# A change to a kernel

A Trainium2 kernel in raw Bass. Each change is traced through the code before it is run; then its result is given, and at the end why.

## The inputs

From the reference program:

~~~python
kernel_name = 'mk_conv_seq_d2_conv_nchw384_r4_aada41'
~~~

The reference program's inputs, by name, type and shape:

~~~text
x: float32 [32, 96, 32, 32]
L0_conv_key_v_input_reduction: float32 [32, 96, 32, 32]
L0_conv_wq: float32 [256, 96]
L0_conv_sq: float32 [256]
L0_conv_bq: float32 [256]
L0_conv_wkv: float32 [32, 96]
L0_conv_skv: float32 [32]
L0_conv_bkv: float32 [32]
L0_conv_wp: float32 [96, 256]
L0_conv_sp: float32 [96]
L0_conv_bp: float32 [96]
L0_conv_w1: float32 [384, 96]
L0_conv_s1: float32 [384]
L0_conv_b1: float32 [384]
L0_conv_wdw: float32 [384, 1, 3, 3]
L0_conv_bdw: float32 [384]
L0_conv_w2: float32 [96, 384]
L0_conv_s2: float32 [96]
L0_conv_b2: float32 [96]
L1_conv_g1: float32 [96]
L1_conv_b1: float32 [96]
L1_conv_Wc: float32 [96, 16, 3, 3]
L1_conv_g2: float32 [96]
L1_conv_b2: float32 [96]
L1_conv_w_fc1: float32 [96, 384]
L1_conv_b_fc1: float32 [384]
L1_conv_w_fc2: float32 [384, 96]
L1_conv_b_fc2: float32 [96]
~~~

## The kernel

This version passes the check below. Parts that the changes do not touch are left out, as marked.

~~~python
import numpy as np
from contextlib import ExitStack
import concourse.bass as bass
from concourse import mybir
F32, F16, BF16 = mybir.dt.float32, mybir.dt.float16, mybir.dt.bfloat16
ALU, ACT, AX = mybir.AluOpType, mybir.ActivationFunctionType, mybir.AxisListType
NIMG, CH, HW = 32, 96, 32
GROUPS, GC = 6, 16
PX, PY = 4, 2
AR, AC = HW // PY, HW // PX
BR, BC = AR + 1, AC + 1
CHUNK = 4
A_COLS, B_COLS = CHUNK * AR * AC, CHUNK * BR * BC
ITERS = 25
EPS = 1e-6
H_SCALE, W_SCALE, NU_SCALE = 2.0 ** 14, 2.0 ** 8, 2.0 ** -4
# ... lines 17 to 22 stand in the diff
        sb = lambda n, s, d=F32: ctx.enter_context(nc.sbuf_tensor("nn_" + n, s, d))
        sem = lambda n: ctx.enter_context(nc.semaphore("nn_" + n))
        wsum = sb("wsum", [128, GROUPS]); wrec = sb("wrec", [128, GROUPS])
        w1 = sb("w1", [128, 2, 2, 2, GROUPS, 128], F16)
        w2 = sb("w2", [128, 2, 2, 2, GROUPS, 128], F16)
        ident = sb("ident", [128, 128], F16)
        blk = sb("blk", [128, 8, GC])
        hf = [sb(f"hf{u}", [128, GROUPS, A_COLS]) for u in (0, 1)]
        wz1 = sb("wz1", [128, 3, GROUPS, 128], F16)
        wz2 = sb("wz2", [128, 3, GROUPS, 128], F16)
        hh = [sb(f"hh{u}", [128, GROUPS, CHUNK, BR, AC], F16) for u in (0, 1)]
        z1 = [sb(f"z1{u}", [128, GROUPS, A_COLS], F16) for u in (0, 1)]
        z2 = [sb(f"z2{u}", [128, GROUPS, CHUNK, BR, AC], F16) for u in (0, 1)]
        zn = sb("zn", [128, 2, GROUPS, CHUNK, BR, BC], F16)
        zn1, zn2 = zn[:, 0], zn[:, 1]
        hl = [sb(f"hl{u}", [128, GROUPS, A_COLS], F16) for u in (0, 1)]
        xs = [sb(f"xs{u}", [128, GROUPS, CHUNK, NB_B]) for u in (0, 1)]
        nh_flat = sb("nh", [128, GROUPS * B_COLS], F16)
        nl_flat = sb("nl", [128, GROUPS * B_COLS], F16)
        nh, nl = (t[:, :].rearrange("p (g i r c) -> p g i r c", g=GROUPS, i=CHUNK, r=BR) for t in (nh_flat, nl_flat))
        taps = lambda t: t.rearrange("p (g c s x) -> p g c s x", g=GROUPS, c=GC, s=4)
# ... lines 44 to 52 stand in the diff
        P1 = [ctx.enter_context(nc.psum_tensor(f"nn_P1{i}", [128, 2, 512], F32)) for i in range(2)]
        P2 = [ctx.enter_context(nc.psum_tensor(f"nn_P2{i}", [128, 512], F32)) for i in range(3)]
        PS = ctx.enter_context(nc.psum_tensor("nn_PS", [128, 512], F32))
        w_loaded, zeroed, w_step = map(sem, ("w_loaded", "zeroed", "w_step"))
        w_placed, w_turned, w_copied, mask_step, id_done, blk_done = map(sem, ("w_placed", "w_turned", "w_copied", "mask_step", "id_done", "blk_done"))
        w_packed = sem("w_packed")
        x_loaded = [sem(f"x_loaded{u}") for u in (0, 1)]
# ... lines 60 to 74 stand in the diff
        hi16 = np.float16(H_SCALE / CH)
        hi, lo = (float(np.array([v, v], np.float16).view(np.float32)[0]) for v in (hi16, H_SCALE / CH - float(hi16)))
        start_hh = lambda e, c: e.memset(hh[c][:, :, :, 0:AR].bitcast(F32), hi)
        start_hl = lambda e, c: e.memset(hl[c][:, :, :].bitcast(F32), lo)
        def start_z1(e, c):
            e.memset(z1[c][0:64, :, :].bitcast(F32), hi)
            return e.memset(z1[c][64:128, :, :].bitcast(F32), lo)
        def start_z2(e, c):
            e.memset(z2[c][0:64, :, :, 1:BR].bitcast(F32), hi)
            return e.memset(z2[c][64:128, :, :, 0:AR].bitcast(F32), hi)
# ... lines 85 to 94 left out
        def _(sp):
            sp.wait_ge(zeroed, 1)
            for g in range(GROUPS):
                sp.dma_start(wraw[0:16, g, :, 0:3, :], Wc[16 * g:16 * g + 16]).then_inc(w_loaded, 16)
            sp.wait_ge(w_loaded, 16 * GROUPS)
# ... lines 100 to 105 left out
            def pack_nu_hi(e, q, s):
                e.wait_ge(nu_hi[q], 2 * s + 2)
                e.dma_start(zn[64:128, :, 2 * q:2 * q + 2].rearrange("p z g i r c -> p z (g i r c)"),
                            nh[64:128, 2 * q:2 * q + 2].rearrange("p g i r c -> p (g i r c)").unsqueeze(1).broadcast_to((64, 2, 2 * B_COLS))).then_inc(nu_packed[q], 16)
                e.dma_start(flat(zn2, q)[0:64, :, 0:B_COLS - BC], flat(nh, q)[64:128, :, BC:B_COLS]).then_inc(nu_packed[q], 16)
# ... lines 111 to 164 stand in the diff
                pair(sp, j, True)
            pair(sp, PAIRS - 1, False)
            for u in (0, 1):
                sp.wait_ge(h_stored[u], 16 * GROUPS * PAIRS)
            for q in range(3):
                sp.wait_ge(h_packed[0][q], 64 * ITERS * PAIRS)
        @block.gpsimd
        def _(pool):
# ... lines 173 to 176 left out
            pool.memset(blk[:, :, :], 1.0 / H_SCALE).then_inc(mask_step, 1)
# ... lines 178 to 182 left out
                               pattern=[[GC, 8], [0, GC]], channel_multiplier=-1).then_inc(blk_done, 1)
            def add(e, c, g, d):
                e.wait_ge(h_raw, 6 * d + g + 1)
# ... lines 186 to 220 stand in the diff
                    e.wait_ge(h_stored[u], 96 * j + 96)
            def first(e, j):
                e.wait_ge(zeroed, 4)
                for c in (0, 1):
                    start_hh(e, c)
                    start_hl(e, c).then_inc(h_init_pool, 1)
# ... lines 227 to 296 stand in the diff
        @block.vector
# ... lines 298 to 305 stand in the diff
            dve.wait_ge(w_loaded, 16 * (GROUPS + PX * PY - 1))
            wf = wraw[:, :, :, :, :].rearrange("p g c s x -> p g (c s x)")
            fl = wraw[:, :, :, :, :].rearrange("p g c s x -> p (g c s x)")
            dve.scalar_tensor_tensor(fl, fl, -1.0, fl, ALU.mult, ALU.max).then_inc(w_step, 1)
            dve.wait_ge(w_step, 1)
            dve.tensor_reduce(wsum[:, :], wf, AX.X, ALU.add).then_inc(w_step, 1)
            dve.wait_ge(w_step, 2)
            dve.tensor_scalar(wsum[:, :], wsum[:, :], EPS, 1.0 / W_SCALE, ALU.max, ALU.mult).then_inc(w_step, 1)
# ... lines 314 to 316 left out
            for g in range(GROUPS):
                dve.tensor_scalar(wf[:, g, :], wf[:, g, :], wrec[:, g:g + 1], None, ALU.mult).then_inc(w_step, 1)
            dve.wait_ge(w_step, 4 + GROUPS)
            fh, fo = (t[:, :, :, :, :].rearrange("p g c s x -> p (g c s x)") for t in (whi, wlo))
            dve.tensor_copy(fh, fl).then_inc(w_step, 1)
            dve.wait_ge(w_step, 5 + GROUPS)
            dve.tensor_tensor(fo, fl, fh, ALU.subtract).then_inc(w_step, 1)
            dve.wait_ge(w_step, 6 + GROUPS)
# ... lines 325 to 345 left out
                dve.tensor_copy(z[0:64, 2, :, :], w[near, 1, 0, 1, :, :]).then_inc(w_packed, 1)
                dve.tensor_copy(z[64:128, 2, :, :], w[near, 1, 1, 1, :, :]).then_inc(w_packed, 1)
# ... lines 348 to 434 stand in the diff
                for c in (0, 1):
# ... lines 436 to 450 stand in the diff
        @block.tensor
        def _(pe):
# ... lines 453 to 474 left out
            def reconstruct_near(u, k, out):
# ... lines 476 to 481 left out
                mm.then_inc(recon, 1)
            def correlate(k):
                for a in (0, 1):
                    for wp, dp in PASSES:
                        pe.matmul(P2[k % 3][:, :], w2[:, wp, a, 0, k, :], (nh, nl)[dp][:, k, :, 1 - a:1 - a + AR, 1:BC],
                                  start=(a, wp, dp) == (0, 0, 0), stop=False)
            def correlate_near(k):
                for a in (0, 1):
                    pe.matmul(P2[k % 3][:, :], wz2[:, a, k, :], zn1[:, k, :, 1 - a:1 - a + AR, 0:AC], start=False, stop=False)
                pe.matmul(P2[k % 3][:, :], wz2[:, 2, k, :], zn2[:, k, :, 0:AR, 0:AC], start=False, stop=True).then_inc(ratio, 1)
# ... lines 492 to 535 stand in the diff
MQ, HID = HEADS * KD, 4 * CH
PIX = HW * HW
HALF = PIX // 2
TAPS = 9
def attention_block(nc, x_in, wq, sq, bq, wkv, skv, bkv, wp, sp_, bp, w1, s1, b1, wdw, bdw, w2, s2, b2, g1, be1, x2_dram, xn_dram):
    ctx = ExitStack()
    with ctx:
        sb = lambda n, s, d=F32: ctx.enter_context(nc.sbuf_tensor("at_" + n, s, d))
# ... lines 544 to 550 left out
        s_xb = ctx.enter_context(nc.semaphore("at_xb"))
# ... lines 552 to 578 left out
        s_nd = ctx.enter_context(nc.semaphore("at_nd"))
        s_nl = ctx.enter_context(nc.semaphore("at_nl"))
# ... lines 581 to 602 left out
        s_xm = ctx.enter_context(nc.semaphore("at_xm"))
        s_xsum = ctx.enter_context(nc.semaphore("at_xsum"))
        s_nt = ctx.enter_context(nc.semaphore("at_nt"))
        s_nr = ctx.enter_context(nc.semaphore("at_nr"))
# ... lines 607 to 648 left out
        xm = [sb(f"xm{i}", [CH, HALF]) for i in (0, 1)]
        nd = sb("nd", [CH, HALF]); nl = sb("nl", [CH, HALF]); ny = sb("ny", [CH, HALF]); nt = sb("nt", [CH, HALF]); nr = sb("nr", [CH, HALF])
        xb = [sb(f"xb{p}", [CH, PX, PY, BR, BC]) for p in (0, 1)]
# ... lines 652 to 722 left out
        def _(e):
# ... lines 724 to 734 left out
            def step(e, i, p, t, conv, att, before):
                o = 1 - p; a = i + 1; ta = t + p
                first = isinstance(i, int) and i < 0
# ... lines 738 to 768 left out
                if att:
                    for h in (0, 1):
# ... lines 771 to 774 left out
                        e.tensor_tensor(inner(xp[o][1]), x1[o][:, HALF * h:HALF * h + HALF].rearrange("p (r c) -> p r c", c=HW),
                                        inner(xp[o][0]), ALU.subtract).then_inc(s_x1_lo, 1)
            images(e, step, lambda e: None)
        @block.scalar
        def _(e):
            e.preload_act_table_set("natural_log_exp_and_others")
            e.wait_ge(s_start, 1)
            def step(e, i, p, t, conv, att, before):
                o = 1 - p; a = i + 1; ta = t + p
                first = isinstance(i, int) and i < 0
                def relu(h, m):
                    u = 3 * h + m
                    e.wait_ge(s_conv, 6 * i + u + 1)
# ... lines 788 to 794 stand in the diff
                    if n == 1:
                        e.wait_ge(s_var, H + 1)
                        e.activation(vl[:, :], PL[0][0:CH, :], ACT.Ln, bias=eps_c[:, :]).then_inc(s_vl, 1)
# ... lines 798 to 805 stand in the diff
                    e.wait_ge(s_q, 4 * a + v + 1)
                    if not first or v >= 2:
                        e.wait_ge(s_e_lo, 4 * a + v - 1)
                    e.activation(e32[v % 2][:, :], PB[:, v % 2, :], ACT.Exp).then_inc(s_e32, 1)
                    e.wait_ge(s_e32, 4 * a + v + 1)
                    if not first:
                        e.wait_ge(s_at, 4 * a + v - 3)
                    e.activation(e16[0][:, v, :], e32[v % 2][:, :], ACT.Copy).then_inc(s_e_hi, 1)
                def s_inv(v):
# ... lines 815 to 817 left out
                    e.activation(sl[:, :], PA[:, 0, :], ACT.Ln).then_inc(s_s_l, 1)
# ... lines 819 to 821 left out
                    e.activation(sy[v % 2][:, :], sl[:, :], ACT.Exp, scale=-1.0).then_inc(s_s_y, 1)
                def a_hi(v):
# ... lines 824 to 826 left out
                    e.activation(a16[0][:, v, :], a32[v % 2][:, :], ACT.Copy).then_inc(s_a_hi, 1)
                H = 2 * i if conv else None
                if att:
# ... lines 830 to 832 left out
                    e.activation(x16[0][:, :], x32[o][:, :], ACT.Copy).then_inc(s_x_hi, 1)
                if conv: relu(0, 0)
                if att:
                    e.wait_ge(s_kcopy, a + 1)
                    if not first:
                        e.wait_ge(s_kt_psum, a)
                    e.activation(kk[0:32, :], PA[0:32, :, :].rearrange("p a b -> p (a b)"), ACT.Exp, bias=nkmax[:, :], accum_out=ksum[:, :]).then_inc(s_kexp, 1)
                    for r in (0, 1):
# ... lines 841 to 847 stand in the diff
                if conv: relu(0, 2)
# ... lines 849 to 855 stand in the diff
                if conv: relu(1, 2); norm(H, 1)
                if att:
                    a_hi(3)
                    for h in (0, 1):
                        e.wait_ge(s_x1, 2 * a + h + 1)
                        if not first and not (isinstance(i, int) and i < 1):
                            e.wait_ge(s_conv, 6 * (a - 1))
                        e.activation(xp[o][0][0:CH, 1 + 16 * h:17 + 16 * h, 1:HW + 1],
# ... lines 864 to 870 stand in the diff
                    if n == 1:
                        e.wait_ge(s_var, H + 1)
                        e.activation(vl[:, :], PL[0][0:CH, :], ACT.Ln, bias=eps_c[:, :]).then_inc(s_vl, 1)
# ... lines 874 to 890 stand in the diff
                last = e.memset(bd[h][:, :], 0.0)
            e.memset(mean_w[:, :], 1.0 / CH); e.memset(sum_w[:, :], 1.0 / X_SCALE)
# ... lines 893 to 897 left out
            for t_, c in [(wq_r[:, m, 0:CH], sq_c[:, m:m + 1]) for m in (0, 1)] + [(wkv_r[:, 0:CH], skv_c[:, :])] + \
                    [(w1_r[:, m, 0:CH], s1_c[:, m:m + 1]) for m in range(3)] + [(wp_r[:, :], sp_c[:, :]), (w2_r[:, :], s2_c[:, :])]:
                e.tensor_scalar(t_, t_, c, None, ALU.mult).then_inc(s_w_scaled, 1)
            e.wait_ge(s_w_scaled, 8)
            for q, (src, rows, k, hi, lo) in enumerate(turns):
                def tap(z):
# ... lines 904 to 906 left out
                    e.tensor_scalar(stage[z % 4][:, :], w1_r[:, m, :], wdw_c[:, m, t:t + 1], None, ALU.mult).then_inc(s_tap, 1)
# ... lines 908 to 918 left out
            def x2_make(H, o_or_p, h):
                e.wait_ge(s_mlp, H + 1)
                e.scalar_tensor_tensor(x2[h][:, :], PL[0][0:CH, :], b2_c[:, :], x1[o_or_p][:, HALF * h:HALF * h + HALF], ALU.add, ALU.add).then_inc(s_x2, 1)
            def norm_scale(H):
                e.wait_ge(s_vy, H + 1)
                e.scalar_tensor_tensor(va[:, :], PL[0][0:CH, :], 1e-6, vy[:, :], ALU.add, ALU.mult).then_inc(s_va, 1)
                e.wait_ge(s_va, H + 1)
                e.tensor_tensor(vb[:, :], va[:, :], vy[:, :], ALU.mult).then_inc(s_vb, 1)
                e.wait_ge(s_vb, H + 1)
                e.scalar_tensor_tensor(vr[:, :], vb[:, :], 3.0, vy[:, :], ALU.subtract, ALU.mult).then_inc(s_vr, 1)
                e.wait_ge(s_vr, H + 1)
                e.scalar_tensor_tensor(va[:, :], PL[1][0:CH, :], -0.5, vr[:, :], ALU.mult, ALU.mult).then_inc(s_xnorm, 1)
                e.wait_ge(s_xnorm, H + 1)
                e.tensor_scalar(vb[:, :], va[:, :], g1_c[:, :], be1_c[:, :], ALU.mult, ALU.add).then_inc(s_xaff, 1)
                e.wait_ge(s_xaff, H + 1)
            def norm_floor(H, h):
                e.tensor_scalar(xm[h][:, :], vb[:, :], EPS, None, ALU.max).then_inc(s_xm, 1)
            def sum_clamp(H):
                e.wait_ge(s_xsum, H + 1)
# ... lines 938 to 947 stand in the diff
                    for lo, xs_ in ((True, slice(0, 3)), (False, slice(3, 4))):
                        if lo:
                            w = lambda t_: v(t_).rearrange("c r (k x) -> c x r k", x=4)[:, 1:4]
                            out = xb[p][:, 0:3, y, r0:r0 + 8, 1:9]
# ... lines 952 to 958 stand in the diff
                def hidden_hi(h, m):
                    u = 3 * h + m
                    e.wait_ge(s_hd, 6 * i + u + 1)
                    if before:
                        e.wait_ge(s_mlp, 2 * i + h - 1)
                    e.tensor_copy(hd16[0][:, u, :], hd32[u % 2][:, :]).then_inc(s_hd_hi, 1)
                def q_max(r):
                    e.wait_ge(s_qt, 2 * a + r + 1)
                    if not first:
                        e.wait_ge(s_q_spread, 2 * a)
                    e.tensor_reduce(qm[:, 4 * r:4 * r + 4, :].rearrange("p t h -> p (t h)"), PBf.rearrange("p (g k) -> p g k", k=KD), AX.X, ALU.max).then_inc(s_q_max, 1)
                def s_newton(v):
                    e.wait_ge(s_s_y, 4 * a + v + 1)
                    e.tensor_tensor(st[:, :], PA[:, 0, :], sy[v % 2][:, :], ALU.mult).then_inc(s_s_t, 1)
                    e.wait_ge(s_s_t, 4 * a + v + 1)
                    e.scalar_tensor_tensor(sr[:, :], st[:, :], 2.0, sy[v % 2][:, :], ALU.subtract, ALU.mult, reverse0=True).then_inc(s_s_r, 1)
# ... lines 975 to 1048 left out
        def _(e):
# ... lines 1050 to 1073 left out
            def step(e, i, p, t, conv, att, before):
                o = 1 - p; a = i + 1
                first = isinstance(i, int) and i < 0
# ... lines 1077 to 1164 left out
def token_mlp(nc, x2_dram, h_dram, g2, be2, wf1, bf1, wf2, bf2, out):
    ctx = ExitStack()
    with ctx:
        sb = lambda n, s, d=F32: ctx.enter_context(nc.sbuf_tensor("ml_" + n, s, d))
# ... lines 1169 to 1227 left out
        def _(e):
# ... lines 1229 to 1241 left out
            def norm(b, p, early):
                if not (isinstance(b, int) and b == B - 1):
                    load(b + 1, 1 - p, isinstance(b, int) and b == 0)
# ... lines 1245 to 1254 left out
        def _(e):
# ... lines 1256 to 1258 left out
            def norm(b, p, early):
                for u in range(UNITS):
                    e.wait_ge(s_yn_hi, UNITS * b + u + 1)
                    if not early:
                        e.wait_ge(s_fc1, 3 * (UNITS * (b - 2) + u) + 3)
                    e.tensor_tensor(y16[1][:, p, u, :], yn[u % 2][:, :], y16[0][:, p, u, :], ALU.subtract).then_inc(s_yn_lo, 1)
# ... lines 1265 to 1274 left out
        def _(e):
            e.wait_ge(s_ready, 1)
            def norm(b, p, early):
# ... lines 1278 to 1324 left out
        def _(e):
# ... lines 1326 to 1340 left out
            def norm(b, p, early):
                for v in (0, 1):
                    i = 2 * p + v
                    e.wait_ge(s_hn, 4 * b + 2 * v + 2)
                    e.wait_ge(s_x_loaded[i], 8 * (b - p) + 16)
                    if not early:
                        e.wait_ge(s_out, UNITS * (b - 2) + 2 * v + 2)
                    e.tensor_tensor(yt[i][:, :], hn[v][:, :], xt[i][:, :], ALU.add).then_inc(s_y, 1)
                for u in range(UNITS):
                    n = UNITS * b + u
                    e.wait_ge(s_vy, n + 1)
                    e.scalar_tensor_tensor(va[:, :], PV[u % 2][0:CH, :], 1e-5, vy[u % 2][:, :], ALU.add, ALU.mult).then_inc(s_va, 1)
                    e.wait_ge(s_va, n + 1)
                    e.tensor_tensor(vb[:, :], va[:, :], vy[u % 2][:, :], ALU.mult).then_inc(s_vb, 1)
                    e.wait_ge(s_vb, n + 1)
                    e.scalar_tensor_tensor(vr[:, :], vb[:, :], 3.0, vy[u % 2][:, :], ALU.subtract, ALU.mult).then_inc(s_vr, 1)
                    e.wait_ge(s_vr, n + 1)
                    if not (isinstance(b, int) and b == 0 and u < 2):
                        e.wait_ge(s_yn_lo, n - 1)
                    e.scalar_tensor_tensor(yn[u % 2][:, :], PX_[u % 2][0:CH, :], -0.5, vr[:, :], ALU.mult, ALU.mult).then_inc(s_yn, 1)
                    e.wait_ge(s_yn, n + 1)
# ... lines 1362 to 1379 left out
        def _(e):
# ... lines 1381 to 1386 left out
            def norm(b, p, early):
                def variance(u):
                    n = UNITS * b + u
                    e.wait_ge(s_sqr, n + 1)
                    if not (isinstance(b, int) and b == 0 and u < 2):
                        e.wait_ge(s_va, n - 1)
                    e.matmul(PV[u % 2][0:CH, :], mean_w[:, :], sqr[u % 2][:, :], start=True, stop=True).then_inc(s_var, 1)
                for u in range(UNITS):
                    n = UNITS * b + u
                    if u % 2 == 0:
                        e.wait_ge(s_y, 2 * b + u // 2 + 1)
                    if not (isinstance(b, int) and b == 0 and u < 2):
                        e.wait_ge(s_yn, n - 1)
                    e.matmul(PX_[u % 2][0:CH, :], centre[:, :], yt[2 * p + u // 2][:, HALF * (u % 2):HALF * (u % 2) + HALF], start=True, stop=True).then_inc(s_centred, 1)
                    if u % 2 == 1:
                        variance(u - 1); variance(u)
# ... lines 1403 to 1445 left out
~~~

## The check

Each version is built for the chip and then run in the instruction-level simulator with its race detector on. The run must end, and the outputs must be finite and agree with the reference within bounds. A version can fail by a data race, a semaphore race, a deadlock, NaN or inf, wrong values, a read of memory that it has not written, or a refusal by the build. The simulator fills memory that was never written with NaN and refuses most reads of bytes that still belong to an earlier tile. The race detector takes semaphore waits and drains, with what follows from them, as order. Queue order serves between TensorE's matmuls and transposes, except in the row-tile case below; on another engine it does not order a compute instruction's write after an earlier compute instruction's read, whatever the distance. It also counts as data races, when nothing orders them, two engines on one PSUM bank and 32-partition quadrant, reads included; two matmuls from different row tiles of one tiling mode into one bank and quadrant; and two Pool instructions in which different Q7 cores both read or both write the same 16 partitions, the cores being counted from each operand's start partition. A wait on an engine's compute instruction covers its earlier compute instructions. Most reads of SBUF or PSUM bytes last written under another tensor's name are refused, padding included.

## Change 1, to the kernel above

~~~diff
--- before.py
+++ after.py
@@ -17,6 +17,7 @@
 X_SCALE = H_SCALE * W_SCALE * NU_SCALE
 NB_A, NB_B = AR * AC, BR * BC
 RING = 3
+OUTSIDE = 2.0 ** 36
 def nnmf(nc, Wc, x_dram, h_dram):
     ctx = ExitStack()
     with ctx:
@@ -44,9 +45,7 @@
         n_taps = GROUPS * GC * 4 * 3
         wraw = taps(nl_flat[:, 0:2 * n_taps].bitcast(F32))
         whi, wlo = taps(nh_flat[:, 0:n_taps]), taps(nh_flat[:, n_taps:2 * n_taps])
-        dd = [sb(f"dd{i}", [128, B_COLS]) for i in range(RING)]
         yy = [sb(f"yy{i}", [128, B_COLS]) for i in range(RING)]
-        xy = [sb(f"xy{i}", [128, B_COLS]) for i in range(RING)]
         low_c = sb("low_c", [128, 2])
         acc = [sb(f"acc{u}", [128, A_COLS]) for u in (0, 1)]
         sc, sy, sr = (sb(n, [128, A_COLS]) for n in ("sc", "sy", "sr"))
@@ -60,15 +59,19 @@
         h_stored = [sem(f"h_stored{u}") for u in (0, 1)]
         h_packed = [[sem(f"h_packed{u}{q}") for q in range(3)] for u in (0, 1)]
         nu_packed = [sem(f"nu_packed{q}") for q in range(3)]
-        recon, clamped, logged, inverted, newton, x_over, nu_done, nu_lo = map(sem, ("recon", "clamped", "logged", "inverted", "newton", "x_over", "nu_done", "nu_lo"))
+        recon, weighed, logged, inverted, nu_back, nu_lo = map(sem, ("recon", "weighed", "logged", "inverted", "nu_back", "nu_lo"))
         nu_hi = [sem(f"nu_hi{q}") for q in range(3)]
-        ratio, h_raw, summed, total, s_clamp, s_log, s_inv, s_refined = map(sem, ("ratio", "hraw", "summed", "total", "sclamp", "slog", "sinv", "s_refined"))
-        h_norm, h_hi, h_lo, h_init, h_init_pool, sum_done = map(sem, ("h_norm", "h_hi", "h_lo", "h_init", "h_init_pool", "sum_done"))
+        ratio, h_raw, summed, total, s_clamp, s_log, s_inv, s_back, s_refined = map(sem, ("ratio", "hraw", "summed", "total", "sclamp", "slog", "sinv", "s_back", "s_refined"))
+        h_near, h_far, h_hi, h_lo, h_init, h_init_pool, sum_done = map(sem, ("h_near", "h_far", "h_hi", "h_lo", "h_init", "h_init_pool", "sum_done"))
         block = ctx.enter_context(nc.Block())
         SLOTS = 2 * ITERS
         PAIRS = NIMG // (2 * CHUNK)
         Pv = [p[:, :, 0:B_COLS // 2] for p in P1]
-        half = lambda t: t[:, :].rearrange("p (b n) -> p b n", b=2)
+        half = lambda t: t.rearrange("p (b n) -> p b n", b=2)
+        flat_nu = lambda t, k: t[:, k].rearrange("p i r c -> p (i r c)")
+        inside = lambda c, q: hh[c][:, 2 * q:2 * q + 2, :, 0:AR].rearrange("p g i r c -> p (g i) (r c)")
+        blocks = lambda t, q: t[:, 2 * q:2 * q + 2, :].rearrange("p g (i n) -> p (g i) n", i=CHUNK)
+        S_LOW = EPS * X_SCALE / H_SCALE
         def PT(q):
             bank = (P1[0][:, 0, :], P1[0][:, 1, :], P1[1][:, 0, :], P1[1][:, 1, :])[q % 4]
             return bank.bitcast(F16)[:, 0:512]
@@ -111,54 +114,53 @@
             def pack_nu_lo(e, q, s):
                 e.wait_ge(nu_lo, 6 * s + 2 * q + 2)
                 e.dma_start(flat(zn1, q)[0:64], flat(nl, q)[64:128]).then_inc(nu_packed[q], 16)
-            def pack_h_hi(e, c, q, norms):
+            def pack_h_hi(e, c, q, splits):
                 k = 2 * q
-                e.wait_ge(h_hi, 6 * norms + k + 2)
-                e.dma_start(z1[c][0:64, k:k + 2].rearrange("p g (i n) -> p (g i) n", i=CHUNK),
-                            hh[c][0:64, k:k + 2, :, 0:AR].rearrange("p g i r c -> p (g i) (r c)")).then_inc(h_packed[c][q], 16)
+                e.wait_ge(h_hi, 3 * splits + q + 1)
+                e.dma_start(z1[c][0:64, k:k + 2].rearrange("p g (i n) -> p (g i) n", i=CHUNK), inside(c, q)[0:64]).then_inc(h_packed[c][q], 16)
                 e.dma_start(flat(z2[c], q)[0:64, :, AC:], flat(hh[c], q)[0:64, :, 0:CHUNK * BR * AC - AC]).then_inc(h_packed[c][q], 16)
                 e.dma_start(flat(z2[c], q)[64:128], flat(hh[c], q)[0:64]).then_inc(h_packed[c][q], 16)
-            def pack_h_lo(e, c, q, norms):
+            def pack_h_lo(e, c, q, splits):
                 k = 2 * q
-                e.wait_ge(h_lo, 6 * norms + k + 2)
+                e.wait_ge(h_lo, 3 * splits + q + 1)
                 e.dma_start(z1[c][64:128, k:k + 2, :], hl[c][0:64, k:k + 2, :]).then_inc(h_packed[c][q], 16)
-            def slot(e, u, s, m, depth, packed):
-                if depth == 2:
-                    pack_h_hi(e, u, 2, m - 2)
-                    pack_h_lo(e, u, 2, m - 2)
-                pack_nu_hi(e, 0, s)
-                pack_nu_lo(e, 0, s)
-                pack_nu_hi(e, 1, s)
-                pack_nu_lo(e, 1, s)
-                if depth:
-                    pack_h_hi(e, 1 - u, 0, m - 1)
-                    pack_h_lo(e, 1 - u, 0, m - 1)
+            def slot(e, u, s, m, depth):
+                o = 1 - u
+                for q in (0, 1):
+                    pack_nu_hi(e, q, s)
+                    pack_nu_lo(e, q, s)
+                if depth:
+                    pack_h_hi(e, o, 0, m - 1)
+                    pack_h_lo(e, o, 0, m - 1)
+                    pack_h_hi(e, o, 1, m - 1)
                 pack_nu_hi(e, 2, s)
+                if depth:
+                    pack_h_lo(e, o, 1, m - 1)
                 pack_nu_lo(e, 2, s)
                 if depth:
-                    pack_h_hi(e, 1 - u, 1, m - 1)
-                    pack_h_lo(e, 1 - u, 1, m - 1)
+                    pack_h_hi(e, o, 2, m - 1)
+                    pack_h_lo(e, o, 2, m - 1)
             def load_x(e, u, j):
                 for g in range(GROUPS):
                     e.dma_start(xs[u][:, g, :, :], x_dram[bass.ds(8 * j + 4 * u, 4), g].rearrange("i p n -> p i n")).then_inc(x_loaded[u], 16)
-            def store_h(e, u, j):
-                for g in range(GROUPS):
+            def store_h(e, u, j, groups):
+                for g in groups:
                     e.dma_start(h_dram[bass.ds(8 * j + 4 * u, 4), g].rearrange("i p n -> p i n"), hf[u][:, g, :].rearrange("p (i n) -> p i n", i=4)).then_inc(h_stored[u], 16)
             def pair(e, j, more):
-                slot(e, 0, SLOTS * j, 0, 0, 0)
-                slot(e, 1, SLOTS * j + 1, (SLOTS - 1) * j + 1, 1, 0)
+                slot(e, 0, SLOTS * j, 0, 0)
+                slot(e, 1, SLOTS * j + 1, (SLOTS - 1) * j + 1, 1)
                 with e.Fori(1, ITERS) as i:
-                    slot(e, 0, SLOTS * j + 2 * i, (SLOTS - 1) * j + 2 * i, 2, 0)
-                    slot(e, 1, SLOTS * j + 2 * i + 1, (SLOTS - 1) * j + 2 * i + 1, 2, 0)
-                pack_h_hi(e, 0, 2, (SLOTS - 1) * j + SLOTS - 2)
-                pack_h_lo(e, 0, 2, (SLOTS - 1) * j + SLOTS - 2)
+                    slot(e, 0, SLOTS * j + 2 * i, (SLOTS - 1) * j + 2 * i, 2)
+                    slot(e, 1, SLOTS * j + 2 * i + 1, (SLOTS - 1) * j + 2 * i + 1, 2)
                 if more:
                     for u in (0, 1):
-                        e.wait_ge(x_over, 6 * SLOTS * j + 6 * SLOTS - 6 * (1 - u))
+                        e.wait_ge(weighed, 6 * SLOTS * j + 6 * SLOTS - 6 * (1 - u))
                         load_x(e, u, j + 1)
                 for u in (0, 1):
-                    e.wait_ge(h_norm, 6 * SLOTS * j + 6 * SLOTS - 6 * (1 - u))
-                    store_h(e, u, j)
+                    e.wait_ge(h_near, SLOTS * j + SLOTS - (1 - u))
+                    store_h(e, u, j, (0, 1))
+                    e.wait_ge(h_far, 2 * SLOTS * j + 2 * SLOTS - 2 * (1 - u))
+                    store_h(e, u, j, (2, 3, 4, 5))
             for u in (0, 1):
                 load_x(sp, u, 0)
             with sp.Fori(0, PAIRS - 1) as j:
@@ -186,35 +188,29 @@
                 if g > 1:
                     e.wait_ge(summed, 4 * d + g - 1)
                 e.tensor_tensor(acc[c][:, :], (acc[c][:, :] if g > 1 else hf[c][:, 0, :]), hf[c][:, g, :], ALU.add).then_inc(summed, 1)
-            def times_x(e, u, k, s, depth):
-                if depth or k >= RING:
-                    e.wait_ge(nu_lo, 6 * s + k - RING + 1)
-                e.wait_ge(inverted, 6 * s + k + 1)
-                e.tensor_tensor(xy[k % RING][:, :], xs[u][:, k, :, :].rearrange("p i n -> p (i n)"), yy[k % RING][:, :], ALU.mult).then_inc(x_over, 1)
-            def nu_low(e, k, s):
-                e.wait_ge(nu_hi[k // 2], 2 * s + k % 2 + 1)
-                e.tensor_tensor(nl[:, k].rearrange("p i r c -> p (i r c)"), xy[k % RING][:, :],
-                                nh[:, k].rearrange("p i r c -> p (i r c)"), ALU.subtract).then_inc(nu_lo, 1)
+            def normalise(e, c, q, s):
+                e.wait_ge(s_refined, s)
+                e.tensor_tensor(hf[c][:, 2 * q:2 * q + 2, :], hf[c][:, 2 * q:2 * q + 2, :], sr[:, :].unsqueeze(1).broadcast_to((128, 2, A_COLS)), ALU.mult).then_inc(h_far, 1)
+            def low(e, c, q, splits):
+                e.wait_ge(h_hi, 3 * splits + q + 1)
+                e.tensor_tensor(hl[c][:, 2 * q:2 * q + 2, :].rearrange("p g (i n) -> p (g i) n", i=CHUNK), blocks(hf[c], q), inside(c, q), ALU.subtract).then_inc(h_lo, 1)
             def slot(e, u, s, m, depth, packed):
-                times_x(e, u, 0, s, depth)
-                if depth:
-                    add(e, 1 - u, 4, s - 1)
-                nu_low(e, 0, s)
-                times_x(e, u, 1, s, depth)
-                times_x(e, u, 2, s, depth)
-                nu_low(e, 1, s)
-                nu_low(e, 2, s)
-                times_x(e, u, 3, s, depth)
-                times_x(e, u, 4, s, depth)
-                nu_low(e, 3, s)
-                times_x(e, u, 5, s, depth)
-                nu_low(e, 4, s)
+                o = 1 - u
+                if depth:
+                    add(e, o, 4, s - 1)
+                    normalise(e, o, 1, s)
+                    low(e, o, 0, m - 1)
+                    normalise(e, o, 2, s)
                 add(e, u, 1, s)
-                nu_low(e, 5, s)
+                if depth:
+                    low(e, o, 1, m - 1)
+                    low(e, o, 2, m - 1)
                 add(e, u, 2, s)
                 add(e, u, 3, s)
             def last(e, s, m, j):
                 add(e, 1, 4, s - 1)
+                normalise(e, 1, 1, s)
+                normalise(e, 1, 2, s)
                 for q in range(3):
                     e.wait_ge(h_packed[0][q], 64 * ITERS * j + 64 * ITERS)
                 for u in (0, 1):
@@ -227,70 +223,65 @@
                 for c in (0, 1):
                     start = e.memset(hf[c][:, :, :], H_SCALE / CH)
                 start.then_inc(h_init_pool, 1)
-                for u in (0, 1):
-                    e.wait_ge(x_loaded[u], 96 * j + 96)
             schedule(pool, first, slot, last)
         @block.scalar
         def _(act):
             act.preload_act_table_set("natural_log_exp_and_others")
             act.wait_ge(zeroed, 2)
+            def logarithm(e, k, s, depth):
+                n = 6 * s
+                e.wait_ge(weighed, n + k + 1)
+                if depth or k >= RING:
+                    e.wait_ge(nu_lo, n + k - RING + 1)
+                e.activation(half(yy[k % RING][:, :]), Pv[k % 2], ACT.Ln).then_inc(logged, 1)
+            def exponential(e, k, s):
+                e.wait_ge(logged, 6 * s + k + 1)
+                e.activation(yy[k % RING][:, :], yy[k % RING][:, :], ACT.Exp, scale=-1.0).then_inc(inverted, 1)
             def nu_high(e, k, s):
-                e.wait_ge(nu_done, 6 * s + k + 1)
-                e.activation(nh[:, k].rearrange("p i r c -> p (i r c)"), xy[k % RING][:, :], ACT.Copy).then_inc(nu_hi[k // 2], 1)
-            def split(e, c, g, norms):
-                e.wait_ge(h_norm, 6 * norms + g + 1)
-                e.activation(hh[c][:, g, :, 0:AR].rearrange("p i r c -> p i (r c)"),
-                             hf[c][:, g, :].rearrange("p (i n) -> p i n", i=CHUNK), ACT.Copy).then_inc(h_hi, 1)
+                e.wait_ge(inverted, 6 * s + k + 1)
+                e.activation(flat_nu(nh, k), yy[k % RING][:, :], ACT.Copy).then_inc(nu_hi[k // 2], 1)
+            def invert(e, k, s, depth):
+                logarithm(e, k, s, depth)
+                exponential(e, k, s)
+                nu_high(e, k, s)
+            def split(e, c, q, s):
+                if q:
+                    e.wait_ge(h_far, 2 * s - 2 + q)
+                else:
+                    e.wait_ge(h_near, s)
+                e.activation(inside(c, q), blocks(hf[c], q), ACT.Copy).then_inc(h_hi, 1)
+            def clamp_sum(e, s):
+                e.wait_ge(total, s)
+                e.activation(sc[:, :], PS[:, :], ACT.Relu, bias=low_c[:, 0:1]).then_inc(s_clamp, 1)
             def log_sum(e, s):
                 e.wait_ge(s_clamp, s)
-                e.activation(sy[:, :], sc[:, :], ACT.Ln).then_inc(s_log, 1)
+                e.activation(sy[:, :], sc[:, :], ACT.Ln, bias=low_c[:, 1:2]).then_inc(s_log, 1)
             def exp_sum(e, s):
                 e.wait_ge(s_log, s)
                 e.activation(sy[:, :], sy[:, :], ACT.Exp, scale=-1.0).then_inc(s_inv, 1)
-            def clamp(e, k, s, depth):
-                n = 6 * s
-                e.wait_ge(recon, n + k + 1)
-                if depth or k >= RING:
-                    e.wait_ge(nu_done, n + k - RING + 1)
-                e.activation(half(dd[k % RING]), Pv[k % 2], ACT.Relu, bias=low_c[:, 0:1]).then_inc(clamped, 1)
-            def logarithm(e, k, s):
-                n = 6 * s
-                e.wait_ge(clamped, n + k + 1)
-                e.activation(yy[k % RING][:, :], dd[k % RING][:, :], ACT.Ln, bias=low_c[:, 1:2]).then_inc(logged, 1)
-            def exponential(e, k, s):
-                n = 6 * s
-                e.wait_ge(logged, n + k + 1)
-                e.activation(yy[k % RING][:, :], yy[k % RING][:, :], ACT.Exp, scale=-1.0).then_inc(inverted, 1)
-            def invert(e, k, s, depth):
-                clamp(e, k, s, depth)
-                logarithm(e, k, s)
-                exponential(e, k, s)
             def slot(e, u, s, m, depth, packed):
+                o = 1 - u
                 invert(e, 0, s, depth)
-                nu_high(e, 0, s)
                 invert(e, 1, s, depth)
-                invert(e, 2, s, depth)
-                nu_high(e, 1, s)
-                clamp(e, 3, s, depth)
+                if depth:
+                    clamp_sum(e, s)
+                logarithm(e, 2, s, depth)
                 if depth:
                     log_sum(e, s)
-                logarithm(e, 3, s)
+                exponential(e, 2, s)
                 if depth:
                     exp_sum(e, s)
-                exponential(e, 3, s)
+                nu_high(e, 2, s)
+                invert(e, 3, s, depth)
+                if depth:
+                    split(e, o, 0, s)
+                    split(e, o, 1, s)
                 invert(e, 4, s, depth)
                 invert(e, 5, s, depth)
                 if depth:
-                    split(e, 1 - u, 0, s - 1)
-                    split(e, 1 - u, 1, s - 1)
-                nu_high(e, 4, s)
-                nu_high(e, 5, s)
-                if depth:
-                    split(e, 1 - u, 2, s - 1)
-                    split(e, 1 - u, 3, s - 1)
-                    split(e, 1 - u, 4, s - 1)
-                    split(e, 1 - u, 5, s - 1)
+                    split(e, o, 2, s)
             def last(e, s, m, j):
+                clamp_sum(e, s)
                 log_sum(e, s)
                 exp_sum(e, s)
             schedule(act, lambda e, j: None, slot, last)
@@ -298,8 +289,8 @@
         def _(dve):
             dve.memset(wraw[:, :, :, :, :], 0.0).then_inc(zeroed, 1)
             dve.memset(w1[:, :, :, :, :, :].bitcast(F32), 0.0)
-            dve.memset(low_c[:, 0:1], -EPS * H_SCALE * W_SCALE)
-            dve.memset(low_c[:, 1:2], EPS * H_SCALE * W_SCALE).then_inc(zeroed, 1)
+            dve.memset(low_c[:, 0:1], -S_LOW)
+            dve.memset(low_c[:, 1:2], S_LOW).then_inc(zeroed, 1)
             for u in (0, 1):
                 dve.memset(hh[u][:, :, :, :, :].bitcast(F32), 0.0)
                 dve.memset(z2[u][:, :, :, :, :].bitcast(F32), 0.0).then_inc(zeroed, 1)
@@ -348,87 +339,61 @@
             def update(e, c, g, d):
                 e.wait_ge(ratio, 6 * d + g + 1)
                 e.tensor_tensor(hf[c][:, g, :], P2[g % 3][:, :], hf[c][:, g, :], ALU.mult).then_inc(h_raw, 1)
-            def clamp_sum(e, c, s):
-                e.wait_ge(total, s)
-                e.tensor_scalar(sc[:, :], PS[:, :], EPS * X_SCALE / H_SCALE, None, ALU.max).then_inc(s_clamp, 1)
             def last_add(e, c, s):
                 e.wait_ge(summed, 4 * s)
                 e.wait_ge(h_raw, 6 * s)
                 e.tensor_tensor(acc[c][:, :], acc[c][:, :], hf[c][:, 5, :], ALU.add).then_inc(sum_done, 1)
             def refine_sum(e, s):
                 e.wait_ge(s_inv, s)
-                e.tensor_tensor(sc[:, :], sc[:, :], sy[:, :], ALU.mult).then_inc(s_refined, 1)
-                e.wait_ge(s_refined, 2 * s - 1)
+                e.scalar_tensor_tensor(sc[:, :], PS[:, :], S_LOW, sy[:, :], ALU.max, ALU.mult).then_inc(s_back, 1)
+                e.wait_ge(s_back, s)
                 e.scalar_tensor_tensor(sr[:, :], sc[:, :], 2.0, sy[:, :], ALU.subtract, ALU.mult, reverse0=True).then_inc(s_refined, 1)
-                e.wait_ge(s_refined, 2 * s)
-            def normalise(e, c, g):
-                e.tensor_tensor(hf[c][:, g, :], hf[c][:, g, :], sr[:, :], ALU.mult).then_inc(h_norm, 1)
-            def low(e, c, g, norms):
-                e.wait_ge(h_hi, 6 * norms + g + 1)
-                e.tensor_tensor(hl[c][:, g, :].rearrange("p (i n) -> p i n", i=CHUNK), hf[c][:, g, :].rearrange("p (i n) -> p i n", i=CHUNK),
-                                hh[c][:, g, :, 0:AR].rearrange("p i r c -> p i (r c)"), ALU.subtract).then_inc(h_lo, 1)
+            def normalise(e, c, s):
+                e.wait_ge(s_refined, s)
+                e.tensor_tensor(hf[c][:, 0:2, :], hf[c][:, 0:2, :], sr[:, :].unsqueeze(1).broadcast_to((128, 2, A_COLS)), ALU.mult).then_inc(h_near, 1)
+            def weigh(e, u, k, s):
+                e.wait_ge(recon, 6 * s + k + 1)
+                e.scalar_tensor_tensor(Pv[k % 2], Pv[k % 2], EPS * H_SCALE * W_SCALE, half(xs[u][:, k, :, :].rearrange("p i n -> p (i n)")),
+                                       ALU.max, ALU.mult).then_inc(weighed, 1)
             def residual(e, k, s):
-                e.wait_ge(inverted, 6 * s + k + 1)
-                e.scalar_tensor_tensor(dd[k % RING][:, :], dd[k % RING][:, :], EPS * H_SCALE * W_SCALE, yy[k % RING][:, :],
-                                       ALU.add, ALU.mult).then_inc(newton, 1)
+                e.wait_ge(nu_hi[k // 2], 2 * s + k % 2 + 1)
+                e.tensor_tensor(Pv[k % 2], Pv[k % 2], half(flat_nu(nh, k)), ALU.mult).then_inc(nu_back, 1)
+            def nu_low(e, k, s):
+                e.wait_ge(nu_back, 6 * s + k + 1)
+                e.scalar_tensor_tensor(half(flat_nu(nl, k)), Pv[k % 2], 1.0, half(yy[k % RING][:, :]),
+                                       ALU.subtract, ALU.mult, reverse0=True).then_inc(nu_lo, 1)
             def finish_nu(e, k, s):
-                e.wait_ge(x_over, 6 * s + k + 1)
-                e.wait_ge(newton, 6 * s + k + 1)
-                e.scalar_tensor_tensor(xy[k % RING][:, :], dd[k % RING][:, :], 2.0, xy[k % RING][:, :],
-                                       ALU.subtract, ALU.mult, reverse0=True).then_inc(nu_done, 1)
-            def nu_high(e, k, s):
-                e.wait_ge(nu_done, 6 * s + k + 1)
-                e.tensor_copy(nh[:, k].rearrange("p i r c -> p (i r c)"), xy[k % RING][:, :]).then_inc(nu_hi[k // 2], 1)
+                residual(e, k, s)
+                nu_low(e, k, s)
             def slot(e, u, s, m, depth, packed):
                 o = 1 - u
-                residual(e, 0, s)
+                if depth < 2:
+                    e.wait_ge(x_loaded[u], 96 * packed + 96)
+                weigh(e, u, 0, s)
+                finish_nu(e, 0, s)
+                weigh(e, u, 1, s)
                 if depth:
                     update(e, o, 4, s - 1)
-                finish_nu(e, 0, s)
-                if depth == 2:
-                    low(e, u, 4, m - 2)
-                if depth:
                     update(e, o, 5, s - 1)
-                if depth == 2:
-                    low(e, u, 5, m - 2)
-                if depth:
                     last_add(e, o, s)
-                residual(e, 1, s)
                 finish_nu(e, 1, s)
-                if depth:
-                    clamp_sum(e, o, s)
-                residual(e, 2, s)
+                weigh(e, u, 2, s)
+                weigh(e, u, 3, s)
+                if depth:
+                    refine_sum(e, s)
                 finish_nu(e, 2, s)
-                nu_high(e, 2, s)
-                if depth:
-                    refine_sum(e, s)
-                residual(e, 3, s)
-                if depth:
-                    normalise(e, o, 0)
-                    normalise(e, o, 1)
-                finish_nu(e, 3, s)
-                if depth:
-                    normalise(e, o, 2)
-                nu_high(e, 3, s)
-                residual(e, 4, s)
-                residual(e, 5, s)
-                if not depth:
+                if depth:
+                    normalise(e, o, s)
+                else:
                     e.wait_ge(h_init_pool, 3 * packed + 3)
                 update(e, u, 0, s)
+                finish_nu(e, 3, s)
+                update(e, u, 1, s)
+                weigh(e, u, 4, s)
+                weigh(e, u, 5, s)
                 finish_nu(e, 4, s)
-                update(e, u, 1, s)
-                if depth:
-                    low(e, o, 0, m - 1)
-                    low(e, o, 1, m - 1)
                 finish_nu(e, 5, s)
-                if depth:
-                    normalise(e, o, 3)
-                    normalise(e, o, 4)
-                    normalise(e, o, 5)
-                    low(e, o, 2, m - 1)
                 update(e, u, 2, s)
-                if depth:
-                    low(e, o, 3, m - 1)
                 update(e, u, 3, s)
             def first(e, j):
                 e.wait_ge(zeroed, 4)
@@ -436,15 +401,11 @@
                     start_z1(e, c)
                     start_z2(e, c).then_inc(h_init, 1)
             def last(e, s, m, j):
-                low(e, 0, 4, m - 2)
-                low(e, 0, 5, m - 2)
                 update(e, 1, 4, s - 1)
                 update(e, 1, 5, s - 1)
                 last_add(e, 1, s)
-                clamp_sum(e, 1, s)
                 refine_sum(e, s)
-                for g in range(6):
-                    normalise(e, 1, g)
+                normalise(e, 1, s)
                 for q in range(3):
                     e.wait_ge(h_packed[0][q], 64 * ITERS * j + 64 * ITERS)
             schedule(dve, first, slot, last)
@@ -492,44 +453,54 @@
             def sum_up(e, c, s):
                 e.wait_ge(sum_done, s)
                 e.matmul(PS[:, :], blk[:, :, :].rearrange("p x c -> p (x c)"), acc[c][:, :], start=True, stop=True).then_inc(total, 1)
-            def recon_group(e, u, k, s, m, depth, packed, sum_it=False):
+            def recon_group(e, u, k, s, m, depth, packed):
                 if depth or k >= 2:
-                    e.wait_ge(clamped, 6 * s + k - 1)
+                    e.wait_ge(nu_lo, 6 * s + k - 1)
                 if depth == 2:
-                    e.wait_ge(h_lo, 6 * m - 12 + k + 1)
+                    e.wait_ge(h_lo, 3 * m - 6 + k // 2 + 1)
                 out = reconstruct(u, k)
-                if sum_it and depth:
-                    sum_up(e, 1 - u, s)
                 if depth == 2:
                     e.wait_ge(h_packed[u][k // 2], 64 * packed)
                 reconstruct_near(u, k, out)
-            def correlate_pair(e, q, s, first=False):
-                for g in (2 * q, 2 * q + 1):
-                    e.wait_ge(nu_lo, 6 * s + g + 1)
-                    if not first or g >= 3:
-                        e.wait_ge(h_raw, 6 * s + g - 2)
-                    correlate(g)
-                e.wait_ge(nu_packed[q], 48 * s + 48)
-                correlate_near(2 * q)
-                correlate_near(2 * q + 1)
+            def correlate_group(e, g, s, first=False):
+                e.wait_ge(nu_lo, 6 * s + g + 1)
+                if not first or g >= 3:
+                    e.wait_ge(h_raw, 6 * s + g - 2)
+                correlate(g)
+            def close_group(e, g, s):
+                e.wait_ge(nu_packed[g // 2], 48 * s + 48)
+                correlate_near(g)
             def slot(e, u, s, m, depth, packed):
                 if depth == 1:
                     e.wait_ge(h_init, 2 * packed + 2)
                 recon_group(e, u, 0, s, m, depth, packed)
                 if depth:
-                    correlate_pair(e, 2, s - 1)
+                    correlate_group(e, 4, s - 1)
                 recon_group(e, u, 1, s, m, depth, packed)
+                if depth:
+                    close_group(e, 4, s - 1)
+                    correlate_group(e, 5, s - 1)
+                    close_group(e, 5, s - 1)
                 recon_group(e, u, 2, s, m, depth, packed)
-                recon_group(e, u, 3, s, m, depth, packed, sum_it=True)
+                if depth:
+                    sum_up(e, 1 - u, s)
+                recon_group(e, u, 3, s, m, depth, packed)
+                for g in (0, 1):
+                    correlate_group(e, g, s, first=not depth)
+                    close_group(e, g, s)
                 recon_group(e, u, 4, s, m, depth, packed)
                 recon_group(e, u, 5, s, m, depth, packed)
-                correlate_pair(e, 0, s, first=not depth)
-                correlate_pair(e, 1, s, first=not depth)
+                for g in (2, 3):
+                    correlate_group(e, g, s, first=not depth)
+                    close_group(e, g, s)
             def first(e, j):
                 e.wait_ge(h_init, 2 * j + 1)
                 e.wait_ge(h_init_pool, 3 * j + 2)
             def last(e, s, m, j):
-                correlate_pair(e, 2, s - 1)
+                correlate_group(e, 4, s - 1)
+                correlate_group(e, 5, s - 1)
+                close_group(e, 4, s - 1)
+                close_group(e, 5, s - 1)
                 sum_up(e, 1, s)
             schedule(pe, first, slot, last)
 HEADS, KD = 8, 32
@@ -788,7 +759,7 @@
                     if before or u >= 2:
                         e.wait_ge(s_hd_lo, 6 * i + u - 1)
                     e.activation(hd32[u % 2][:, :], PC[u % 2][:, :], ACT.Relu, bias=bdw_c[:, m:m + 1]).then_inc(s_hd, 1)
-                def norm(H, n):
+                def norm(H, n, h=None):
                     if n == 0:
                         e.wait_ge(s_centred, H + 1)
                         e.activation(sqr[:, :], PL[1][0:CH, :], ACT.Square).then_inc(s_sqr, 1)
@@ -798,8 +769,8 @@
                         e.wait_ge(s_vl, H + 1)
                         e.activation(vy[:, :], vl[:, :], ACT.Exp, scale=-0.5).then_inc(s_vy, 1)
                     if n == 2:
-                        e.wait_ge(s_nd, H + 1)
-                        e.activation(nl[:, :], nd[:, :], ACT.Ln).then_inc(s_nl, 1)
+                        e.wait_ge(s_xm, H + 1)
+                        e.activation(nl[:, :], xm[h][:, :], ACT.Ln).then_inc(s_nl, 1)
                         e.wait_ge(s_nl, H + 1)
                         e.activation(ny[:, :], nl[:, :], ACT.Exp, scale=-1.0).then_inc(s_ny, 1)
                 def q_exp(v):
@@ -841,7 +812,7 @@
                         e.wait_ge(s_q_max, 2 * a + r + 1)
                         e.activation(qe[:, 4 * r:4 * r + 4, :, :].rearrange("p t h k -> p (t h) k"),
                                      qm[:, 4 * r:4 * r + 4, :].rearrange("p t h -> p (t h)").unsqueeze(2).to_broadcast([128, 32, KD]), ACT.Copy).then_inc(s_q_spread, 1)
-                if before: norm(H - 2, 2)
+                if before: norm(H - 2, 2, 0)
                 if conv: relu(0, 1)
                 if before: norm(H - 1, 0)
                 if att: q_exp(0); q_exp(1)
@@ -849,7 +820,7 @@
                 if before: norm(H - 1, 1)
                 if att: q_exp(2); q_exp(3)
                 if conv: relu(1, 0)
-                if before: norm(H - 1, 2)
+                if before: norm(H - 1, 2, 1)
                 if att: s_inv(0); s_inv(1); a_hi(0)
                 if conv: relu(1, 1); norm(H, 0)
                 if att: a_hi(1); s_inv(2); s_inv(3); a_hi(2)
@@ -864,7 +835,7 @@
                                      x1[o][:, HALF * h:HALF * h + HALF].rearrange("p (r c) -> p r c", c=HW), ACT.Copy).then_inc(s_x1_hi, 1)
             def tail(e):
                 H = 2 * NIMG - 2
-                def norm(H, n):
+                def norm(H, n, h=None):
                     if n == 0:
                         e.wait_ge(s_centred, H + 1)
                         e.activation(sqr[:, :], PL[1][0:CH, :], ACT.Square).then_inc(s_sqr, 1)
@@ -874,17 +845,17 @@
                         e.wait_ge(s_vl, H + 1)
                         e.activation(vy[:, :], vl[:, :], ACT.Exp, scale=-0.5).then_inc(s_vy, 1)
                     if n == 2:
-                        e.wait_ge(s_nd, H + 1)
-                        e.activation(nl[:, :], nd[:, :], ACT.Ln).then_inc(s_nl, 1)
+                        e.wait_ge(s_xm, H + 1)
+                        e.activation(nl[:, :], xm[h][:, :], ACT.Ln).then_inc(s_nl, 1)
                         e.wait_ge(s_nl, H + 1)
                         e.activation(ny[:, :], nl[:, :], ACT.Exp, scale=-1.0).then_inc(s_ny, 1)
-                norm(H, 2); norm(H + 1, 0); norm(H + 1, 1); norm(H + 1, 2)
+                norm(H, 2, 0); norm(H + 1, 0); norm(H + 1, 1); norm(H + 1, 2, 1)
             images(e, step, tail)
         @block.vector
         def _(e):
             for p in (0, 1):
                 e.memset(x32[p][CH:CH + 1, :], 1.0)
-                e.memset(xb[p][:, :, :, :, :], 0.0)
+                e.memset(xb[p][:, :, :, :, :], OUTSIDE)
                 for h in (0, 1):
                     last = e.memset(xp[p][h][:, :, :], 0.0)
             for h in (0, 1):
@@ -938,10 +909,10 @@
                 e.tensor_scalar(nd[:, :], PL[1][0:CH, :], EPS / X_SCALE, None, ALU.max).then_inc(s_nd, 1)
             def divide(H, h, p):
                 e.wait_ge(s_ny, H + 1)
-                e.tensor_tensor(nt[:, :], nd[:, :], ny[:, :], ALU.mult).then_inc(s_nt, 1)
+                e.tensor_tensor(nt[:, :], xm[h][:, :], ny[:, :], ALU.mult).then_inc(s_nt, 1)
                 e.wait_ge(s_nt, H + 1)
                 e.scalar_tensor_tensor(nr[:, :], nt[:, :], 2.0, ny[:, :], ALU.subtract, ALU.mult, reverse0=True).then_inc(s_nr, 1)
-                e.wait_ge(s_nr, H + 1)
+                e.wait_ge(s_nr, H + 1); e.wait_ge(s_nd, H + 1)
                 for y in (0, 1):
                     r0 = 8 * h + (1 - y if y == 0 else 0)
                     v = lambda t_: t_[:, :].rearrange("c (r y n) -> c y r n", y=2, n=HW)[:, 1 - y]
@@ -952,7 +923,7 @@
                         else:
                             w = lambda t_: v(t_).rearrange("c r (k x) -> c x r k", x=4)[:, 0:1]
                             out = xb[p][:, 3:4, y, r0:r0 + 8, 0:8]
-                        e.tensor_tensor(out, w(xm[h]), w(nr), ALU.mult).then_inc(s_xb, 1)
+                        e.tensor_tensor(out, w(nd), w(nr), ALU.mult).then_inc(s_xb, 1)
             def step(e, i, p, t, conv, att, before):
                 o = 1 - p; a = i + 1; ta = t + p
                 first = isinstance(i, int) and i < 0
~~~

### Trace

1. The hunks, in order.
- `OUTSIDE = 2.0 ** 36` is added.
- `dd` and `xy` are dropped; `yy` keeps its ring of 3.
- Semaphores: `weighed`, `nu_back`, `s_back`, `h_near`, `h_far` arrive; `clamped`, `newton`, `x_over`, `nu_done`, `h_norm` go. New view lambdas.
- SP: packing per pair of groups, new order, split stores.
- Pool: normalises groups 2..5 and makes `hl`.
- ACT: Ln directly from `P1`, Exp, fp16 copy to `nh`, split by pairs, clamp of `PS`.
- DVE: `weigh`, `residual` and `nu_low` on `P1`; normalise of groups 0..1.
- PE: waits on `nu_lo`, `correlate_group` and `close_group`.
- Attention: Ln of `xm[h]`; `xb` becomes `nd * nr`, its border `OUTSIDE`.

2. Values. `nr` is now 1/xm, so `xb` holds sum/x scaled by 1/X_SCALE. `weigh` gives max(P, floor)/x, and Exp(-Ln) gives x/P, the old nu. `nu_low` computes (1 - P·nh)·yy, which is the remainder to first order. Does a border cell still give zero? The floor is 1e-6·2^22 = 4.19, times 2^36 about 2^38; yy is about 2^-38, below half of fp16's least subnormal 2^-24. So `nh` = 0, P·0 = 0, and `nl` rounds to 0. At the top, P near 2^22 gives 2^58, finite. Both halves stay zero.

3. Operands. `Pv` is [128,2,306] fp32, 1224 bytes per bank. `weigh`, `residual`, `nu_low` and the first op of `refine_sum` each have one PSUM and one SBUF tensor input; the Trainium skill's PSUM page allows only one PSUM tensor input and 4-byte PSUM writes from VectorE, and both hold. Pool's `normalise` and `low` touch SBUF only, starting at partition 0. `inside` merges g stride 544 with i stride 136 (4·136 = 544), giving 8 blocks of 128; `blocks` matches.

4. Is `P1[k % 2]` shared safely? Group k: PE `recon`, DVE `weighed`, ACT Ln `logged`, Exp `inverted`, copy `nu_hi`, DVE `nu_back`, then `nu_lo`. `residual` waits `nu_hi[k // 2]` at `2 * s + k % 2 + 1`, after Ln's read. PE waits `nu_lo` at `6 * s + k - 1`: for k=2 that is 6s+1, group 0 done; for k=0, 6s-1, group 4 of the previous slot, same buffer. At depth 0 with k<2 that wait is absent, but at j=1 PE has passed `sum_done` in `last`, and `last_add` there follows every earlier `nu_low` on DVE. No two engines meet on a bank.

5. The `yy` ring. `logarithm` k waits `nu_lo` at `n + k - RING + 1`: k=3 wants 6s+1, so group 0 is through. ACT's own earlier read by `nu_high` is covered through `nu_hi`, `nu_back`, `nu_lo`. At depth 0, k<3, the wait on `weighed` covers the older `nu_low`, since `weigh` is later on DVE. Ordered.

6. `nh`, `nl` and `zn` being rewritten in slot s. `nu_high` k follows PE `recon` k. PE's closes of groups 0..3 of s-1 precede recon 0; closes 4 and 5 precede recon 2. Each close waits `nu_packed` at `48 * s + 48` (its s being s-1 here), covering three DMAs of 16. The new zn DMAs wait `nu_hi` or `nu_lo` of slot s, therefore after those closes. Closed.

7. Sum and scale. `refine_sum` occurs once per s from 50j+1 to 50j+50, so `s_refined` = s. Does writing `sr` overtake readers? Pool's reads in slot s-1 precede its add of group 4, which makes `summed` 4s, awaited by `last_add`; DVE's own read is covered by `wait_ge(s_back, s)`. `sc`: ACT's Relu waits `total`, after DVE's last read; DVE's rewrite waits `s_inv`, after Ln. `PS`: the next `sum_up` waits a `last_add` later than `refine_sum`. Closed.

8. `hf`. Pool's in-place write to 2..5 waits `s_refined`, which via `last_add` covers Pool's adds and DVE's updates. Next update of group 0, set c: `ratio` comes after recon 3, whose wait `3 * m - 6 + k // 2 + 1` requires low 0 and 1. Updates 2 and 3 follow recon 4 and 5, which require low 2. Splits and lows are therefore finished with the bytes.

9. `hh`, `hl`, `z1`, `z2`: split follows `h_near`/`h_far`, hence `total`, hence PE's previous-slot reconstructions, which had waited for `h_packed`. Per pair 49 slots split, three increments each, matching `3 * splits`. Set 0 packs in slots 1,3,..,49: 25·64, equal to `64 * ITERS`. The removed tail packing is now inside slot 49. Counts agree.

10. Deadlock, slot s by hand. DVE: weigh 0, finish 0, weigh 1, update 4 and 5, last_add, finish 1, weigh 2, weigh 3, refine. PE reaches recon 2 on `nu_lo` 6s+1, then `sum_up` on `sum_done`, then recon 3 on 6s+2; all precede weigh 3 on DVE. ACT: invert 0 and 1, clamp, Ln 2, log_sum, Exp 2, exp_sum, copy 2; none waits on refine. Then DVE finish 2, normalise; ACT invert 3, splits 0 and 1 after Pool's `normalise` 1. Pool's add 1 needs update 1, whose close needs only `nu_packed[0]`. Weigh 4 needs recon 4, after close 1 and `nu_lo` of group 2. SP waits on split 1 before pack_nu_hi 2, and split 1 needs nothing from that DMA. `pack_h_lo` 1 needs update 1, already reachable. Progress holds at depths 0, 1, 2; `last` drains 4 and 5 with banks 1 and 2.

11. Loads and stores. `x_loaded` 96·j+96 is now awaited by DVE, the sole reader of `xs`. Reload of set 0 waits `weighed` 300j+294, which is slot 48's last group. Store of set 0 waits `h_near` 50j+49 and `h_far` 100j+98, from slot 49. Correct. The value of `packed` at depths 0 and 1 comes from left-out scheduling lines, but PE's printed `2 * packed + 2` uses it as j.

12. Attention. ACT now waits `s_xm` rather than `s_nd`; Ln reads `xm[h]` just written by `norm_floor`. `divide` adds `wait_ge(s_nd, H + 1)` before reading `nd`. Could `sum_clamp(H+1)` overwrite `nd` under the xb products of H, or Exp H+1 overwrite `ny` under `divide(H)`? If `divide(H)` stands before `norm_scale(H+1)` on DVE, the waits `s_va`, `s_xaff` cover the products, and `s_xm` covers `ny`. ACT issues `norm(H-2, 2, 0)` before `norm(H-1, 0)` and `norm(H-1, 1)`, consistent with that order. The DVE call order is left out, so this remains only possible.

13. No `xm` overwrite under DVE's and ACT's reads: `divide`'s wait on `s_nt` closes its read, and `s_ny` closes ACT's. `nl` reuse follows the chain through `s_vy`, which is later on ACT than the previous Exp.

14. Forecast: the nnmf chain closes at each place, and values match. The riskiest new access is DVE's in-place use of `P1` beside ACT's Ln, closed by `e.wait_ge(nu_hi[k // 2], 2 * s + k % 2 + 1)`. The residual doubt is a race on `nd` or `ny`, dependent on unprinted lines. A pass is expected.

Verdict before the run: it passes the check (chance of passing: 77 in 100).

### Result

The version passed the check. It also gave the right result on a Trainium2 chip.

## Why change 1 passed

A near version failed with a data race:

~~~text
RaceCondition: Single-core race (core 0)
READ(nn_xs0) without proper synchronization with prior op WRITE(nn_xs0) that updates nn_x_loaded0 to 16, but this READ only waited on nn_x_loaded0 >= 0. The prior op is SDMA packets on HWDGE queue of SP (qSPDynamicHW) engines 0,1,2,3,4,5,6,7,8,9,10,11,12,13,14,15 (#397 on engine 0).
Prior Instruction I-4804 :  SP DMACopy out=[dt.float32@nn_xs0_set:[[3672, 128], [153, 4], [1, 153]]] in=[dt.float32@xn_scratch_set:[[153, 128], [117504, 4], [1, 153]]] queue=qSPDynamicHW mode=Copy oob_is_err=True cce_op=AluOpType.bypass single_packet=False ant_dge_precooked=True  update:S[nn_x_loaded0]+=16
[cut]
~~~

From that version to this one:

~~~diff
--- before.py
+++ after.py
@@ -224,6 +224,4 @@
                     start = e.memset(hf[c][:, :, :], H_SCALE / CH)
                 start.then_inc(h_init_pool, 1)
-                for u in (0, 1):
-                    e.wait_ge(x_loaded[u], 96 * j + 96)
             schedule(pool, first, slot, last)
         @block.scalar
@@ -370,4 +368,6 @@
             def slot(e, u, s, m, depth, packed):
                 o = 1 - u
+                if depth < 2:
+                    e.wait_ge(x_loaded[u], 96 * packed + 96)
                 weigh(e, u, 0, s)
                 finish_nu(e, 0, s)
~~~

The easiest place to break is the read of `xs`. Before the change Pool's `times_x` read it, and Pool's `first` held the wait on `x_loaded`. Now DVE's `weigh` is the only printed reader of `xs`, so DVE has to stand behind that wait.

It does: `if depth < 2: e.wait_ge(x_loaded[u], 96 * packed + 96)` precedes `weigh(e, u, 0, s)` in the first slot of each set. Six loads of 16 make 96 per pair.

The near version left that wait in Pool's `first`. There it comes after `start.then_inc(h_init_pool, 1)`, so even DVE's later wait on `h_init_pool` does not carry it over. The message shows the result: a READ of `nn_xs0` that "only waited on nn_x_loaded0 >= 0" after the SP DMA I-4804. It does not name the reader; `weigh` on DVE is the likely one.

The deciding rule agrees between the message and the Trainium skill's DMA page: the data is known to have landed only once the full completion count has arrived, so the reading engine has to be ordered behind that count.

The reload is ordered the other way by `e.wait_ge(weighed, 6 * SLOTS * j + 6 * SLOTS - 6 * (1 - u))`: 300j+294 for set 0, which is slot 48's last group.

The trace in hindsight. The forecast was right. Step 11 decided it: it names DVE as the sole reader of `xs` and finds the wait on DVE, the very line the near version lacked. Step 14 ranked the in-place use of `P1` as riskier; that chain also holds through `nu_hi`. Recounted values 96, 300j+294, 50j+49, 100j+98 and 25·64 all agree.



Step 12 rested on the left-out DVE call order, and step 11 partly on the left-out scheduling for `packed`. The pass settles the open doubt about `nd` and `ny` for the simulator's detector, and the correct chip run is consistent with it.

To carry over. When a change moves the reader of a DMA-loaded buffer to another engine, check that the wait on the load's semaphore moves to that engine before its first read, or that the engine is otherwise ordered behind that count, and that the reload is ordered behind the new reader.
